# A change to a kernel

A Trainium2 kernel in Tile. Each change is traced through the code before it is run; then its result is given, and at the end why.

## The inputs

The reference program's inputs, by name, type and shape:

~~~text
x: float32 [3750, 256]
src: int32 [60000]
dst: int32 [60000]
edge_type_8: int32 [60000]
L0_gnn_conv_weights: float32 [8, 4, 256, 64]
L0_gnn_attn_l: float32 [8, 4, 64]
L0_gnn_attn_r: float32 [8, 4, 64]
L0_gnn_h_bias: float32 [256]
L0_ffn_attention_mask: float32 [8, 1, 1, 512]
L0_ffn_wr: float32 [256, 1]
L0_ffn_br: float32 [1]
L0_ffn_w1: float32 [256, 1024]
L0_ffn_b1: float32 [1024]
L0_ffn_w2: float32 [1024, 256]
L0_ffn_b2: float32 [256]
L1_gnn_W: float32 [256, 256]
L1_gnn_att_src: float32 [4, 64]
L1_gnn_att_dst: float32 [4, 64]
L1_gnn_bias: float32 [256]
L1_ffn_Wr: float32 [256, 8]
L1_ffn_br: float32 [8]
L1_ffn_W1: float32 [8, 256, 512]
L1_ffn_b1: float32 [8, 512]
L1_ffn_W2: float32 [8, 512, 256]
L1_ffn_b2: float32 [8, 256]
L1_ffn_gamma: float32 [256]
L1_ffn_beta: float32 [256]
L2_gnn_Wq: float32 [256, 256]
L2_gnn_bq: float32 [256]
L2_gnn_Wk: float32 [256, 256]
L2_gnn_bk: float32 [256]
L2_gnn_Wv: float32 [256, 256]
L2_gnn_bv: float32 [256]
L2_gnn_Wskip: float32 [256, 256]
L2_gnn_bskip: float32 [256]
L2_gnn_gamma: float32 [256]
L2_gnn_beta: float32 [256]
L2_ffn_gate_w: float32 [256, 8]
L2_ffn_gate_b: float32 [8]
L2_ffn_w1: float32 [8, 256, 1024]
L2_ffn_b1: float32 [8, 1024]
L2_ffn_w2: float32 [8, 1024, 256]
L2_ffn_b2: float32 [8, 256]
L3_gnn_W1: float32 [256, 256]
L3_gnn_b1: float32 [256]
L3_gnn_W2: float32 [256, 256]
L3_gnn_b2: float32 [256]
L3_gnn_a: float32 [1]
L3_ffn_gate_w: float32 [256, 16]
L3_ffn_gate_b: float32 [16]
L3_ffn_w1: float32 [16, 256, 512]
L3_ffn_b1: float32 [16, 512]
L3_ffn_w2: float32 [16, 512, 256]
L3_ffn_b2: float32 [16, 256]
L3_ffn_gamma: float32 [256]
L3_ffn_beta: float32 [256]
~~~

## The kernel

This version passes the check below. Parts that the changes do not touch are left out, as marked.

~~~python
# ... lines 1 to 3 stand in the diff
import concourse.bass as bass
import concourse.tile as tile
from concourse import mybir
from concourse.bass import ds
from concourse.masks import make_identity
F32 = mybir.dt.float32
BF16 = mybir.dt.bfloat16
I32 = mybir.dt.int32
U32 = mybir.dt.uint32
AF = mybir.ActivationFunctionType
ALU = mybir.AluOpType
AX = mybir.AxisListType
ET = mybir.EngineType
PSUM = bass.MemoryType.PSUM
DRAM = bass.MemoryType.DRAM
P = 128
N = 3750
NT = 30
NLAST = N - (NT - 1) * P
NP = NT * P
D = 256
E = 60000
EP, EC = 125, 480
NCH = 560
NB, BP = 5, 112
GC = 7
RB = 112
TD = 17
NV = TD + 1
SPLIT = 5
JS = 5
NQ = NV + SPLIT + JS
NCB = NQ * NT
CAPS = (90, 38, 30, 25, 23, 21, 19, 18, 17, 16, 15, 15, 14, 14, 13, 13, 12,
        12, 12, 11, 11, 11, 11, 10, 10, 10, 10, 10, 10, 3)
TILE_OF = [t for t, n in enumerate(CAPS) for _ in range(n)]
# ... lines 40 to 43 left out
HS = NT // 2
BIG = 1.0e30
TINY = 1.0e-37
PAD_KEY = 4096
PAD_LOC = 1024.0
def flat(ap, pat="p a b -> p (a b)"):
    return ap.rearrange(pat)
class Gnn:
    AHEAD = 2
    def __init__(self, tc, ins, out):
        self.tc, self.nc, self.ins, self.out = tc, tc.nc, ins, out
# ... lines 55 to 60 left out
    def pools(self, stack, **spec):
        got = []
        for name, bufs in spec.items():
            if bufs < 0:
                got.append(stack.enter_context(self.tc.tile_pool(name=name, bufs=-bufs, space=PSUM)))
            else:
                got.append(stack.enter_context(self.tc.tile_pool(name=name, bufs=bufs)))
        return got
    def regs(self, row, engine, max_val):
        _, vals = self.nc.values_load_multi_w_load_instructions(
            row, engines=[engine], min_val=0, max_val=max_val,
            skip_runtime_bounds_check_because="bounded by how the row is built on chip")
        return vals
    def load_w(self, pool, w, name):
        t = pool.tile([P, w.shape[0] // P, w.shape[1]], F32, name=name)
        self.nc.sync.dma_start(t, w.rearrange("(c p) n -> p c n", p=P))
        return t
    def load_row(self, pool, v, name, parts=P):
        t = pool.tile([parts, v.shape[0]], F32, name=name)
        self.nc.sync.dma_start(t, v.partition_broadcast(parts))
        return t
    def ln_stats(self, pool, src, name):
        nc = self.nc
        mv = pool.tile([P, NT, 2], F32, name=name + "_mv")
        rstd = pool.tile([P, NT], F32, name=name + "_rstd")
        st = pool.tile([P, NT, 6], F32, name=name + "_st")
# ... lines 87 to 92 left out
    def row_stats(self, mv, st, src, t):
        self.nc.vector.bn_stats(st, src[:, t, :])
        self.nc.vector.bn_aggr(mv[:, t, :], st)
# ... lines 96 to 98 left out
    def x_stats(self):
        mv = self.kept([P, NT, 2], F32, "x_mv")
        rstd = self.kept([P, NT], F32, "x_rstd")
        return mv, rstd
    def normed(self, out, src, stats, t):
        mv, rstd = stats
        self.nc.vector.tensor_scalar(out, src[:, t, :], mv[:, t, 0:1], rstd[:, t:t + 1],
                                     op0=ALU.subtract, op1=ALU.mult)
    def transposed(self, out, src, pp):
        ps = pp.tile([P, 2, P], F32, name="xT_ps")
# ... lines 109 to 119 left out
    def scatter(self, table, idx, src, group):
        inst = self.nc.gpsimd.indirect_dma_start(
            out=table, out_offset=bass.IndirectOffsetOnAxis(ap=idx, axis=0), in_=src, in_offset=None)
        self.tc.declare_no_dep(inst.ins, group=group, reason="scatters to different rows")
        self.tc.add_to_no_dep_group(group, inst.ins)
# ... lines 125 to 130 left out
        self.dram = stack.enter_context(self.tc.tile_pool(name="dram", bufs=1, space=DRAM))
        c = self.const
        self.ident = c.tile([P, P], F32, name="ident")
        make_identity(nc, self.ident)
        self.iota = c.tile([P, P], F32, name="iota")
        nc.gpsimd.iota(self.iota, pattern=[[1, P]], base=0, channel_multiplier=0,
                       allow_small_or_imprecise_dtypes=True)
        self.iota_p = c.tile([P, 1], F32, name="iota_p")
        nc.gpsimd.iota(self.iota_p, pattern=[[0, 1]], base=0, channel_multiplier=1,
                       allow_small_or_imprecise_dtypes=True)
        self.eps = c.tile([P, 1], F32, name="eps")
# ... lines 142 to 144 left out
        self.before = c.tile([P, P], F32, name="before")
        nc.vector.tensor_scalar(self.before, self.iota, self.iota_p, None, op0=ALU.is_gt)
        self.after = c.tile([P, P], F32, name="after")
        nc.vector.tensor_scalar(self.after, self.iota, self.iota_p, None, op0=ALU.is_lt)
# ... lines 149 to 163 left out
        ps = pp.tile([P, 2, P], F32, name="bin_ps")
# ... lines 165 to 176 left out
        end = pool.tile([parts, nb], F32, name="bin_end")
# ... lines 178 to 187 left out
        nc.gpsimd.iota(ids, pattern=[[1, n]], base=0, channel_multiplier=0,
                       allow_small_or_imprecise_dtypes=True)
        acc = pool.tile([1, n], F32, name="ct_acc")
# ... lines 191 to 193 left out
        nc.vector.tensor_scalar(out, acc, float(top), None, op0=ALU.min)
    def counting_sort(self, keep, rec, key_op, nb, tab, name, pad_rec=None):
        nc = self.nc
        row = keep.tile([EP, EC], I32, name=name + "_row")
# ... lines 198 to 230 left out
                slot = pool.tile([EP, EC], I32, name="slot")
                nc.vector.tensor_copy(slot, pos)
                hi = pool.tile([EP, EC], I32, name="hi")
# ... lines 234 to 236 left out
        group = self.new_group()
# ... lines 238 to 242 left out
        lo = pool.tile(list(key.shape), I32, name=name + "_lo")
        nc.vector.tensor_scalar(lo, key, 127, None, op0=ALU.bitwise_and)
        hi = pool.tile(list(key.shape), I32, name=name + "_hi")
        nc.vector.tensor_scalar(hi, key, 12, None, op0=ALU.arith_shift_right)
        nc.vector.scalar_tensor_tensor(out, hi, PAD_LOC, lo, op0=ALU.mult, op1=ALU.add)
# ... lines 248 to 281 left out
    def block_places(self, tab):
        nc = self.nc
        self.put_dram = self.dram.tile([EP, 2, EC], I32, name="put_dram")
        with ExitStack() as st:
# ... lines 286 to 292 left out
            T, S = new("T"), new("S")
# ... lines 294 to 386 left out
        nc.gpsimd.iota(ids, pattern=[[bp, nb]], base=0, channel_multiplier=1,
                       allow_small_or_imprecise_dtypes=True)
        ge = pool.tile([bp, nb, NT], F32, name=nm + "ge")
# ... lines 390 to 400 left out
        first, last = got
        nc.vector.scalar_tensor_tensor(first, ids, float(P), first, op0=ALU.mult, op1=ALU.add)
        nc.vector.tensor_scalar(first, first, float(E), None, op0=ALU.min)
# ... lines 404 to 406 left out
        at = pool.tile([bp, nb], I32, name=nm + "first2")
        nc.vector.tensor_scalar(at, first, 2.0, None, op0=ALU.mult)
# ... lines 409 to 420 left out
        nc.vector.tensor_scalar(kT, kT, float(PAD_KEY), None, op0=ALU.add)
# ... lines 422 to 436 left out
                junk = work.tile([EP, EC], F32, name="junk")
# ... lines 438 to 465 left out
            g0 = pool.tile([P, NCH], I32, name="g0")
# ... lines 467 to 471 left out
            self.g0_dram = self.dram.tile([P, NCH], I32, name="g0_dram")
# ... lines 473 to 517 left out
    def segments(self, pool, pp, kT, dT):
        nc = self.nc
        S = 3 * P + 1
# ... lines 521 to 532 left out
        last = self.dram.tile([NCH + 1], F32, name="key_last")
# ... lines 534 to 547 left out
        for H in (4, 8):
            B = RB // H
# ... lines 550 to 571 left out
    def dst_onehot(self, pool, c0):
        nc = self.nc
        rows = pool.tile([P, GC * P], BF16, name="rows")
        nc.sync.dma_start(rows, self.dl_dram[c0 * P:(c0 + GC) * P].partition_broadcast(P))
        t = pool.tile([P, GC * P], F32, name="ohT")
        nc.vector.tensor_scalar(t, rows, self.iota_p, None, op0=ALU.is_equal)
        return t
    def heads(self, pool, H):
        nc, B = self.nc, RB // H
# ... lines 581 to 589 left out
        same = pool.tile([RB, RB], F32, name="hd_same")
        nc.vector.tensor_scalar(same, hr, hc, None, op0=ALU.is_equal)
# ... lines 592 to 596 left out
    def attention(self, acc, table, idx, row, W, H, select, logits, with_max=False):
        nc = self.nc
        B, DH = RB // H, D // H
        C = 2 * B + 1
        S = 3 * P + 1
# ... lines 602 to 614 left out
                        gt = gp.tile([P, GC, wide], F32, name="gt")
# ... lines 616 to 669 left out
                    less = sp.tile([RB, H], F32, name="less")
# ... lines 671 to 674 left out
                    fac = sp.tile([P, H], F32, name="fac")
# ... lines 676 to 683 left out
        nc, DH = self.nc, D // H
        for i, gt in enumerate(gts):
# ... lines 686 to 706 left out
    def sum_to_nodes(self, acc, table, idx, loc, ct, width, finish, G=5, bufs=3):
# ... lines 708 to 715 left out
                    gt = gp.tile([P, G, width], F32, name="gt")
# ... lines 717 to 729 left out
        nc, ins = self.nc, self.ins
        R, H, DH = 8, 4, 64
        RH = R * H
# ... lines 733 to 752 left out
                xn = xp.tile([P, D], F32, name="xn")
                self.normed(xn, self.x, stats, t)
                xT = xp.tile([P, 2, P], F32, name="xT")
# ... lines 756 to 772 left out
        nc, R, H = self.nc, 8, 4
        self.feat = self.dram.tile([NP * R, D + H], F32, name="l0_feat")
        self.er_dram = self.dram.tile([P, NT * R * H], F32, name="l0_er_dram")
        with ExitStack() as st:
            pool, = self.pools(st, l0er=1)
            er = pool.tile([P, NT, R * H], F32, name="l0_er")
            def beside():
                self.over = self.edges.tile([EP, 1], F32, name="over")
                self.chunks_by_dst(tab, CAPS)
                self.block_places(tab)
# ... lines 783 to 785 left out
        nc, ins = self.nc, self.ins
        R, H, DH = 8, 4, 64
        RH = R * H
        feat = self.feat
# ... lines 790 to 794 left out
                er = tp.tile([P, NT, RH], F32, name="l0_er")
                nc.sync.dma_start(flat(er), self.er_dram)
                g0 = tp.tile([P, NCH], I32, name="g0")
                nc.sync.dma_start(g0, self.g0_dram)
                typ = tp.tile([P, NCH], I32, name="typ")
                nc.vector.tensor_scalar(typ, g0, 7, None, op0=ALU.bitwise_and)
                toh = tp.tile([P, NCH, R], F32, name="toh")
                nc.vector.tensor_tensor(toh, typ.unsqueeze(2).to_broadcast([P, NCH, R]),
                                        self.iota[:, :R].unsqueeze(1).to_broadcast([P, NCH, R]), ALU.is_equal)
                def select(c, tiles):
                    ohT = self.dst_onehot(ohp, c)
                    ps = pp.tile([P, GC, RH], F32, name="er_ps")
                    for j in range(GC):
                        nc.tensor.matmul(ps[:, j, :], ohT[:, j * P:(j + 1) * P],
                                         flat(er[:, ds(tiles[j], 1), :]), start=True, stop=True)
                    return c, ps
                def logits(out, gt, sel):
                    c, ps = sel
                    s = wp.tile([P, GC, R, H], F32, name="sel")
                    nc.vector.tensor_tensor(s, ps.rearrange("p g (r h) -> p g r h", r=R),
                                            toh[:, c:c + GC].unsqueeze(3).to_broadcast([P, GC, R, H]), ALU.mult)
                    l = wp.tile([P, GC, H], F32, name="l")
                    nc.vector.tensor_reduce(l, s.rearrange("p g r h -> p g h r"), AX.X, ALU.add)
                    nc.vector.tensor_tensor(l, l, gt[:, :, D:D + H], ALU.add)
                    nc.vector.scalar_tensor_tensor(out, l, 0.2, l, op0=ALU.mult, op1=ALU.max)
# ... lines 820 to 973 left out
                    def select(c, tiles):
                        ohT = self.dst_onehot(ohp, c)
                        ps = pp.tile([P, GC, H], F32, name="ad_ps")
                        for j in range(GC):
                            nc.tensor.matmul(ps[:, j, :], ohT[:, j * P:(j + 1) * P],
                                             node[:, ds(tiles[j], 1), :H].rearrange("p a h -> p (a h)"),
                                             start=True, stop=True)
                        return ps
                    def logits(out, gt, ps):
                        l = wp.tile([P, GC, H], F32, name="l")
                        nc.vector.tensor_tensor(l, ps, gt[:, :, D:D + H], ALU.add)
                        nc.vector.scalar_tensor_tensor(out, l, 0.2, l, op0=ALU.mult, op1=ALU.max)
# ... lines 986 to 1015 left out
    def l1_ffn(self):
        nc, ins = self.nc, self.ins
        X, F, T = 8, 512, 3
# ... lines 1019 to 1158 left out
                    def select(c, tiles):
                        ohT = self.dst_onehot(ohp, c)
                        ps = pp.tile([P, GC + 1, D], F32, name="q_ps")
                        for j in range(GC):
                            nc.tensor.matmul(ps[:, j, :], ohT[:, j * P:(j + 1) * P],
                                             flat(q[:, ds(tiles[j], 1), :]), start=True, stop=True)
                        return ps
                    def logits(out, gt, ps):
                        k = gt[:, :, D:]
                        nc.vector.tensor_tensor(k, k, ps[:, :GC], ALU.mult)
                        nc.vector.tensor_reduce(out, k.rearrange("p g (h d) -> p g h d", h=H), AX.X, ALU.add)
# ... lines 1170 to 1327 left out
    def l2_ffn(self, entry):
        nc, ins = self.nc, self.ins
        X, F = 8, 1024
# ... lines 1331 to 1333 left out
        ROWS = CCH * P
        with ExitStack() as st:
# ... lines 1336 to 1363 left out
            with ExitStack() as st2:
                ep, xp, pp, tp = self.pools(st2, f2e=2, f2w=2, f2p=-2, f2tp=-2)
                half = ROWS // 2
                for x in range(X):
                    w1 = self.load_w(ep, ins["L2_ffn_w1"][x], "f2_w1")
                    w2 = self.load_w(ep, ins["L2_ffn_w2"][x], "f2_w2")
                    b1 = ep.tile([P, FC], F32, name="f2_b1")
                    nc.sync.dma_start(b1, ins["L2_ffn_b1"][x].rearrange("(c p) -> p c", p=P))
                    b2 = self.load_row(ep, ins["L2_ffn_b2"][x], "f2_b2")
                    xT = xp.tile([P, 2, ROWS], F32, name="xT")
# ... lines 1374 to 1377 left out
                    hT = xp.tile([P, FC, ROWS], F32, name="hT")
                    for f in range(FC):
                        for q in range(2):
# ... lines 1381 to 1384 left out
                            nc.scalar.activation(hT[:, f, q * half:(q + 1) * half], ps, AF.Relu,
                                                 bias=b1[:, f:f + 1], scale=1.0)
                    for c in range(CCH):
# ... lines 1388 to 1390 left out
                        nc.vector.tensor_tensor(y, ps, b2, ALU.add)
                        r0 = x * ROWS + c * P
                        nc.sync.dma_start(ytab[r0:r0 + P], y)
            with ExitStack() as st2:
                cp, wp = self.pools(st2, f2c=1, f2o=2)
                G, FMAX = 5, 3.4028234663852886e38
                fill = {}
                for v in (0.0, 1e4, -1e4):
                    fill[v] = cp.tile([P, G, D], F32, name=f"fill{len(fill)}")
                    nc.vector.memset(fill[v], v)
                for t0 in range(0, NT, G):
                    y = wp.tile([P, G, D], F32, name="yg")
                    for j in range(G):
                        self.gather(y[:, j, :], ytab, back[:, t0 + j:t0 + j + 1])
                    nc.vector.tensor_tensor(y, y, wt[:, t0:t0 + G].unsqueeze(2).to_broadcast([P, G, D]), ALU.mult)
                    bad = wp.tile([P, G, D], F32, name="bad", bufs=3)
                    nc.vector.tensor_tensor(bad, y, y, ALU.not_equal)
                    nc.vector.copy_predicated(y, bad.bitcast(I32), fill[0.0])
                    for op, lim, v in ((ALU.is_gt, FMAX, 1e4), (ALU.is_lt, -FMAX, -1e4)):
                        bad = wp.tile([P, G, D], F32, name="bad", bufs=3)
# ... lines 1411 to 1416 stand in the diff
        with ExitStack() as outer:
            keep, = self.pools(outer, l3=1)
            self.load_by_src(keep)
            stats = self.ln_stats(keep, self.x, "l3")
            a = self.load_row(keep, ins["L3_gnn_a"], "l3_a")
            inv = {}
            W = D + 1
            acc = keep.tile([P, NT + 1, W], F32, name="l3_accu")
            def ones(gt, c0, g):
                nc.scalar.copy(gt[:, :, D], self.ones[:, :g])
            def inverse(name):
                r = keep.tile([P, NT], F32, name="l3_" + name)
                has = keep.tile([P, NT], F32, name="l3_has" + name)
                nc.vector.tensor_scalar(has, acc[:, :NT, D], 0.0, None, op0=ALU.is_gt)
                nc.vector.tensor_scalar(r, acc[:, :NT, D], 1.0, None, op0=ALU.max)
                nc.vector.reciprocal(r, r)
# ... lines 1433 to 1482 left out
    def l3_ffn(self, entry):
        nc, ins = self.nc, self.ins
        X, F, K = 16, 512, 2
# ... lines 1486 to 1488 left out
        with ExitStack() as st:
# ... lines 1490 to 1589 left out
            T = 3
            wp, pp = self.pools(st, f3o=3, f3op=-3)
            for t0 in range(0, NT, T):
                y = wp.tile([P, T, D], F32, name="f3_yall")
                nc.sync.dma_start(y, xtab[t0 * P:(t0 + T) * P].rearrange("(t p) d -> p t d", p=P))
                mv, rstd = wp.tile([P, T, 2], F32, name="f3_ymv"), wp.tile([P, T], F32, name="f3_yr")
                for t in range(t0, t0 + T):
# ... lines 1597 to 1607 left out
                    bn = wp.tile([P, 6], F32, name="bn")
                    self.row_stats(mv, bn, y, t - t0)
                self.inverse_std(rstd, mv)
                for t in range(t0, t0 + T):
                    row, x = y[:, t - t0, :], self.x[:, t, :]
                    nc.vector.scalar_tensor_tensor(row, row, mv[:, t - t0, 0:1], gamma, op0=ALU.subtract, op1=ALU.mult)
                    nc.vector.scalar_tensor_tensor(x, row, rstd[:, t - t0:t - t0 + 1], x, op0=ALU.mult, op1=ALU.add)
                self.store(t0, t0 + T)
class Regular(Gnn):
    AHEAD = 3
    behind = None
    def dst_onehot(self, pool, c0):
        nc = self.nc
        rows = pool.tile([P, GC * P], BF16, name="rows")
        nc.sync.dma_start(rows, self.dl_dram[c0 * P:(c0 + GC) * P].partition_broadcast(P))
        t = pool.tile([P, GC * P], F32, name="ohT", bufs=2)
        nc.scalar.activation(t, rows, AF.Abs, bias=self.iota_p, scale=-1.0)
        nc.scalar.activation(t, t, AF.Relu, bias=self.ones[:, 0:1], scale=-1.0)
        return t
    def onehot(self, wp, c):
        nc = self.nc
        oh = wp.tile([P, GC, P], F32, name="oh")
        for j in range(GC):
            nc.scalar.activation(oh[:, j, :], self.iota, AF.Abs, bias=self.dloc[:, c + j:c + j + 1],
# ... lines 1632 to 1647 stand in the diff
            st.enter_context(self.tc.manual_schedule(engines={ET.DVE, ET.PE, ET.Activation, ET.Pool}))
            gts, sel, weights, batch = {}, {}, {}, {}
            def joins(k):
                return k > 0 and TILE_OF[k] == TILE_OF[k - 1]
            def starts(k):
                return k == len(TILE_OF) or k % B == 0 or not joins(k)
            def fetch(g):
                gts[g] = gp.tile([P, GC, wide], F32, name="gt")
                for j in range(GC):
                    k = g * GC + j
                    self.gather(gts[g][:, j, :row], table, idx[:, k:k + 1])
            def choose(g):
                sel[g] = select(g * GC, TILE_OF[g * GC:(g + 1) * GC])
            def make_logits(g):
                if g % NG == 0:
                    c0 = g * GC
# ... lines 1664 to 1666 left out
                    seg = sp.tile([RB, S], F32, name="seg_b")
# ... lines 1668 to 1692 left out
            def softmax_2(batch):
# ... lines 1694 to 1709 left out
                if joins(batch["c0"]):
                    al = sp.tile([RB, 1], F32, name="al")
                    nc.vector.scalar_tensor_tensor(al, xs[:, B:B + 1], mc[:, 0:1], ends[:, 2 * C:2 * C + 1],
                                                   op0=ALU.subtract, op1=ALU.mult)
                    nc.scalar.activation(al, al, AF.Exp)
                prev = sp.tile([RB, 1], F32, name="prev")
                nc.vector.tensor_copy(prev, mc[:, P - 1:])
                m = None
                if with_max:
                    nc.tensor.transpose(m_ps, mc, self.ident[:RB, :RB])
                    m = wp.tile([P, B, H], F32, name="m")
                    nc.vector.tensor_tensor(m, m_ps.rearrange("p (h b) -> p b h", h=H),
                                            self.is_last[:, batch["c0"]:batch["c0"] + B].unsqueeze(2)
                                            .to_broadcast([P, B, H]), ALU.mult)
                weights[batch["c0"] // B] = dict(w=w, m=m, al=al, ends=ends, bank=bank)
            def scale_rows(g):
                s, j0, gt = weights[g // NG], g % NG * GC, gts[g]
                wj = s["w"][:, j0:j0 + GC, :]
                rows = gt[:, :, :D].rearrange("p g (h d) -> p g h d", h=H)
                nc.vector.tensor_tensor(rows, rows, wj.unsqueeze(3).to_broadcast([P, GC, H, DH]), ALU.mult)
                nc.scalar.copy(gt[:, :, D:D + H], wj)
# ... lines 1731 to 1737 stand in the diff
                for j in range(GC):
                    k = g * GC + j
                    if starts(k):
                        if len(ready) == SUMS:
                            add()
# ... lines 1743 to 1749 stand in the diff
                nc.vector.tensor_scalar(at, self.iota[:RB], ends[:, 2 * C + 1:], None, op0=ALU.is_equal)
                less = sp.tile([RB, H], F32, name="less")
                nc.vector.scalar_tensor_tensor(less, sh, s["al"], sh, op0=ALU.mult, op1=ALU.subtract)
# ... lines 1753 to 1768 stand in the diff
                if g + 1 < ALL:
                    fetch(g + 1)
                new = g % NG == 0 and NG <= g < ALL + NG
# ... lines 1772 to 1774 left out
                if g < ALL:
                    make_logits(g)
                if g + 1 < ALL:
# ... lines 1778 to 1783 stand in the diff
                    k = g - NG
                    oh = self.onehot(wp, k * GC)
                    s = weights[k // NG]
                    first = k % NG == 0 and joins(k * GC)
                    if first:
                        f_ps = factor(s)
                    scale_rows(k)
                    while ready:
                        add()
                    if first:
# ... lines 1794 to 1799 stand in the diff
        nc = self.nc
        self.blocks = self.dram.tile([P * NCB, 1], I32, name="blocks")
        with ExitStack() as st:
            with ExitStack() as st2:
                wp, = self.pools(st2, none=1)
                none = wp.tile([P, NCB], I32, name="none")
                nc.gpsimd.memset(none, P)
# ... lines 1807 to 1830 stand in the diff
        got = pool.tile([P, K], I32, name="db_got")
        nc.sync.dma_start(got, self.blocks.rearrange("(p k) a -> p (k a)", p=P)[:, :K])
        part = pool.tile([P, K], I32, name="db_part")
        loc = [pool.tile([P, K], BF16, name=f"db_loc{i}") for i in range(2)]
        nc.vector.tensor_scalar(part, got, 255, None, op0=ALU.bitwise_and)
        nc.vector.tensor_copy(loc[0], part)
        nc.vector.tensor_scalar(part, got, 8, None, op0=ALU.arith_shift_right)
        nc.vector.tensor_scalar(part, part, 127, None, op0=ALU.bitwise_and)
# ... lines 1839 to 1844 stand in the diff
                ohs = []
                for q in sets:
                    k = q * NT + h * HS
                    pair = []
                    for i in range(2):
                        oh = wp.tile([P, P, HS], BF16, name=f"db_oh{i}")
                        nc.vector.tensor_tensor(oh, ids, loc[i][:, k:k + HS].unsqueeze(1)
# ... lines 1852 to 1869 stand in the diff
        with ExitStack() as outer:
            keep, sp, gp, wp, xp, pp, tp, ep = self.pools(outer, l3=1, l3s=4, l3g=5, l3w=2, l3x=2, l3p=-2, l3tp=-1,
                                                          l3ep=-2)
            stats = self.ln_stats(keep, self.x, "l3")
            a = self.load_row(keep, ins["L3_gnn_a"], "l3_a")
            w = [self.load_w(keep, ins[f"L3_gnn_W{i}"], f"l3_W{i}") for i in (1, 2)]
            bias = [self.load_row(keep, ins[f"L3_gnn_b{i}"], f"l3_b{i}") for i in (1, 2)]
            idx = dict(x=self.srci[:, SP0:], m=keep.tile([P, JS * NT], I32, name="l3_idxm"))
            loc = dict(x=self.dloc[:, SP0:], m=keep.tile([P, JS * NT], F32, name="l3_locm"))
            with ExitStack() as st:
                pool, = self.pools(st, l3i=1)
                got = pool.tile([P, JS * NT], I32, name="l3_got")
                nc.scalar.dma_start(got, self.blocks.rearrange("(p k) a -> p (k a)", p=P)[:, NCB - JS * NT:])
                part = pool.tile([P, JS * NT], I32, name="l3_part")
                nc.vector.tensor_scalar(part, got, 255, None, op0=ALU.bitwise_and)
                nc.vector.tensor_copy(loc["m"], part)
                nc.vector.tensor_scalar(part, got, 8, None, op0=ALU.arith_shift_right)
                nc.vector.tensor_scalar(idx["m"], part, -float(TD * P), 0.0, op0=ALU.add, op1=ALU.max)
            two, third = {}, {}
            for n, k in (("x", NT), ("m", TD)):
                two[n] = keep.tile([P, k, 2, D], BF16, name="l3_two" + n)
                third[n] = keep.tile([P, k, D + 2], BF16, name="l3_third" + n)
                nc.vector.memset(third[n][:, :, D:], 1.0)
            def split(n, t, v):
                hm, lo = two[n][:, t], third[n][:, t, :D]
# ... lines 1895 to 1899 left out
            def sums(n, blocks, table, cols):
                rows = []
                for c in range(0, len(cols), G):
                    some = cols[c:c + G]
                    gt = gp.tile([P, G, D + 1], F32, name="gt")
# ... lines 1905 to 1983 left out
            def last(t, v):
                nc.vector.tensor_tensor(v, v, bias[1], ALU.add)
                xn = xp.tile([P, D], F32, name="xn")
                self.normed(xn, self.x, stats, t)
                nc.vector.tensor_tensor(v, v, xn, ALU.add)
                prelu(v)
                nc.vector.tensor_tensor(self.x[:, t, :], self.x[:, t, :], v, ALU.add)
                self.enter(entry, t, xp, ep)
# ... lines 1992 to 2029 left out
~~~

## The check

Each version is built for the chip and then run in the instruction-level simulator with its race detector on. The run must end, and the outputs must be finite and agree with the reference within bounds. A version can fail by a data race, a semaphore race, a deadlock, NaN or inf, wrong values, a read of memory that it has not written, or a refusal by the build. The simulator fills memory that was never written with NaN and refuses most reads of bytes that still belong to an earlier tile. Tile gives a tile its slot at its first write; tiles of one tag take their slots in the order in which the code first writes them, while other ready work may be reordered; a deadlock over slots is found when the kernel is built. The race detector takes semaphore waits and drains, with what follows from them, as order. Queue order serves between TensorE's matmuls and transposes, except in the row-tile case below; on another engine it does not order a compute instruction's write after an earlier compute instruction's read, whatever the distance. It also counts as data races, when nothing orders them, two engines on one PSUM bank and 32-partition quadrant, reads included; two matmuls from different row tiles of one tiling mode into one bank and quadrant; and two Pool instructions in which different Q7 cores both read or both write the same 16 partitions, the cores being counted from each operand's start partition. A wait on an engine's compute instruction covers its earlier compute instructions. Most reads of SBUF or PSUM bytes last written under another tensor's name are refused, padding included.

## Change 1, to the kernel above

~~~diff
--- before.py
+++ after.py
@@ -1,3 +1,4 @@
+import itertools
 from contextlib import ExitStack
 import numpy as np
 import concourse.bacc as bacc
@@ -1411,6 +1412,9 @@
                         nc.vector.tensor_scalar(bad, y, lim, None, op0=op)
                         nc.vector.copy_predicated(y, bad.bitcast(I32), fill[v])
                     nc.vector.tensor_tensor(self.x[:, t0:t0 + G, :], self.x[:, t0:t0 + G, :], y, ALU.add)
+                    self.beside_l2_sums()
+    def beside_l2_sums(self):
+        pass
     def l3_gnn(self, entry):
         nc, ins = self.nc, self.ins
         xtab, mtab = (self.dram.tile([NP, D], F32, name="l3_" + n) for n in ("xt", "m"))
@@ -1632,16 +1636,18 @@
                                  scale=-1.0)
         nc.scalar.activation(flat(oh), flat(oh), AF.Relu, bias=self.ones[:, 0:1], scale=-1.0)
         return oh
-    def attention(self, acc, table, idx, row, W, H, select, logits, with_max=False):
+    def attention(self, acc, table, idx, row, W, H, select, logits, with_max=False, bufs=None, sums_bufs=None,
+                  done=None, steps=lambda n: None):
         nc = self.nc
         B, DH = RB // H, D // H
         C = 2 * B + 1
         S = 3 * P + 1
         NG = B // GC
-        SUMS = 4 if H == 4 else 2
+        SUMS = sums_bufs or (4 if H == 4 else 2)
         wide = max(row, W)
         with ExitStack() as st:
-            cp, gp, wp, sp, pt, pg = self.pools(st, at=1, atg=9 if H == 4 else 5, atw=2, ats=2, atp=-2, atsum=-SUMS)
+            cp, gp, wp, sp, pt, pg = self.pools(st, at=1, atg=bufs or (9 if H == 4 else 5), atw=2, ats=2,
+                                                  atp=-2, atsum=-SUMS)
             same, sb, sh = self.heads(cp, H)
             prev = sp.tile([RB, 1], F32, name="prev")
             nc.vector.memset(prev, 0.0)
@@ -1731,7 +1737,7 @@
                 if s["m"] is not None:
                     nc.scalar.copy(gt[:, :, D + H:D + 2 * H], s["m"][:, j0:j0 + GC, :])
                     nc.scalar.copy(gt[:, :, D + 2 * H], self.is_last[:, g * GC:(g + 1) * GC])
-            open_, ready = None, []
+            open_, ready, ring = None, [], None
             def sums(g, oh):
                 nonlocal open_
                 gt = gts.pop(g)
@@ -1743,7 +1749,7 @@
                         open_ = k, pg.tile([P, W], F32, name="sum_ps")
                     nc.tensor.matmul(open_[1], oh[:, j, :], gt[:, j, :W], start=starts(k), stop=starts(k + 1))
                     if starts(k + 1):
-                        ready.append(open_)
+                        ready.append((*open_, k + 1))
             def factor(s):
                 ends, f_ps = s["ends"], s["bank"][:, 2 * P - H:2 * P]
                 at = sp.tile([RB, P], F32, name="at_row")
@@ -1753,16 +1759,24 @@
                 nc.tensor.matmul(f_ps, at, less, start=True, stop=True)
                 return f_ps
             def add():
-                k, ps = ready.pop(0)
+                nonlocal ring
+                k, ps, end = ready.pop(0)
                 t = TILE_OF[k]
-                if not joins(k):
-                    nc.scalar.copy(acc[:, t, :], ps)
-                    return
-                fac = weights[k // B]["fac"]
-                for lo, n in ((0, D), (D, H)):
-                    a = acc[:, t, lo:lo + n].rearrange("p (h d) -> p h d", h=H)
-                    nc.vector.tensor_tensor(a, a, fac.unsqueeze(2).to_broadcast([P, H, n // H]), ALU.mult)
-                nc.vector.tensor_tensor(acc[:, t, :], acc[:, t, :], ps, ALU.add)
+                last = end == len(TILE_OF) or not joins(end)
+                if joins(k):
+                    out = acc[:, t, :] if done is None else ring
+                    fac = weights[k // B]["fac"]
+                    for lo, n in ((0, D), (D, H)):
+                        a = out[:, lo:lo + n].rearrange("p (h d) -> p h d", h=H)
+                        nc.vector.tensor_tensor(a, a, fac.unsqueeze(2).to_broadcast([P, H, n // H]), ALU.mult)
+                    nc.vector.tensor_tensor(out, out, ps, ALU.add)
+                elif done is None or not last:
+                    out = ring = acc[:, t, :] if done is None else wp.tile([P, W], F32, name="ring")
+                    nc.scalar.copy(out, ps)
+                else:
+                    out = ps
+                if done is not None and last:
+                    done(t, out)
             fetch(0)
             choose(0)
             for g in range(-(-ALL // NG) * NG + NG + 1):
@@ -1778,6 +1792,7 @@
                     choose(g + 1)
                 elif g + 1 == ALL and self.behind is not None:
                     self.behind()
+                steps(0)
                 if new:
                     softmax_2(full)
                 if NG <= g < ALL + NG:
@@ -1794,6 +1809,7 @@
                         s["fac"] = fac = sp.tile([P, H], F32, name="fac")
                         nc.vector.tensor_scalar(fac, f_ps, 1.0, None, op0=ALU.add)
                     sums(k, oh)
+                steps(1)
                 while g >= ALL + NG and ready:
                     add()
     def l01(self):
@@ -1807,24 +1823,207 @@
                 nc.sync.dma_start(self.blocks.rearrange("(p k) a -> p (k a)", p=P), none)
             pool, = self.pools(st, put=1)
             group = self.new_group()
-            def beside(gnn, c0, c1):
-                put = pool.tile([EP, 2, c1 - c0], I32, name=f"put{c0}")
-                self.behind = lambda: nc.vector.memset(put, 0)
-                gnn()
-                nc.gpsimd.dma_start(put, self.put_dram[:, :, c0:c1])
-                for c in range(c1 - c0):
-                    self.scatter(self.blocks, put[:, 0, c:c + 1], put[:, 1, c:c + 1], group)
-            beside(self.l0_gnn, 0, 320)
-            self.l0_ffn()
-            beside(self.l1_gnn, 320, EC)
+            def put(c0, c1):
+                rows = pool.tile([EP, 2, 320], I32, name="put")[:, :, :c1 - c0]
+                self.behind = lambda: nc.vector.memset(rows, 0)
+                def issue():
+                    nc.gpsimd.dma_start(rows, self.put_dram[:, :, c0:c1])
+                    for c in range(c1 - c0):
+                        self.scatter(self.blocks, rows[:, 0, c:c + 1], rows[:, 1, c:c + 1], group)
+                return issue
+            self.l0(put(0, 320))
+            issue = put(320, EC)
+            self.l1_gnn()
+            issue()
             self.l1_ffn()
             self.behind = None
+    def l0(self, behind):
+        nc, ins = self.nc, self.ins
+        R, H, DH = 8, 4, 64
+        RH = R * H
+        KEEP, T, FC = N // 2 - 1, 2, 8
+        HALF = NT * P // 2
+        ydram = self.dram.tile([NP, D], F32, name="f0_y")
+        with ExitStack() as st:
+            fp, = self.pools(st, f0=1)
+            row = fp.tile([P, NP], F32, name="f0_row")
+            col = fp.tile([P, NT], F32, name="f0_col")
+            rank = fp.tile([P, NT, 4], F32, name="f0_rank")
+            nc.vector.memset(rank, 0.0)
+            less = fp.tile([P, NT], F32, name="f0_less")
+            nc.vector.memset(less, 0.0)
+            junk = fp.tile([P, P], F32, name="f0_junk")
+            ge = fp.tile([P, HALF], BF16, name="f0_ge")
+            one = fp.tile([P, 1], BF16, name="f0_one")
+            nc.vector.memset(one, 1.0)
+            mv, rstd = fp.tile([P, NT, 2], F32, name="f0_mv"), fp.tile([P, NT], F32, name="f0_rstd")
+            xmv, _ = self.x_stats()
+            wp, hp, pp = self.pools(st, f0w=2, f0h=1, f0p=-1)
+            hbank, ybank, ebank = (pp.tile([P, 512], F32, name=n) for n in ("f0_hb", "f0_yb", "f0_eb"))
+            with ExitStack() as st2:
+                tp, ap, ohp = self.pools(st2, l0t=1, l0a=2, l0oh=self.AHEAD)
+                er = tp.tile([P, NT, RH], F32, name="l0_er")
+                nc.sync.dma_start(flat(er), self.er_dram)
+                g0 = tp.tile([P, NCH], I32, name="g0")
+                nc.sync.dma_start(g0, self.g0_dram)
+                w1 = self.load_w(fp, ins["L0_ffn_w1"], "f0_w1")
+                w2 = self.load_w(fp, ins["L0_ffn_w2"], "f0_w2")
+                b1 = fp.tile([P, FC], F32, name="f0_b1")
+                nc.sync.dma_start(b1, ins["L0_ffn_b1"].rearrange("(c p) -> p c", p=P))
+                b2 = self.load_row(fp, ins["L0_ffn_b2"], "f0_b2")
+                wr = self.load_w(fp, ins["L0_ffn_wr"], "f0_wr")
+                br = self.load_row(fp, ins["L0_ffn_br"], "f0_br")
+                hb = self.load_row(fp, ins["L0_gnn_h_bias"], "l0_hb")
+                wrb = fp.tile([P, 2, P], F32, name="f0_wrb")
+                nc.vector.tensor_copy(wrb, wr.to_broadcast([P, 2, P]))
+                toh = tp.tile([P, NCH, R], BF16, name="toh")
+                with ExitStack() as st3:
+                    typ = self.pools(st3, l0ty=1)[0].tile([P, NCH], I32, name="typ")
+                    nc.vector.tensor_scalar(typ, g0, 7, None, op0=ALU.bitwise_and)
+                    nc.vector.tensor_tensor(toh, typ.unsqueeze(2).to_broadcast([P, NCH, R]),
+                                            self.iota[:, :R].unsqueeze(1).to_broadcast([P, NCH, R]), ALU.is_equal)
+                def select(c, tiles):
+                    ohT = self.dst_onehot(ohp, c)
+                    ps = ebank[:, c // GC % 2 * 256:][:, :GC * RH].rearrange("p (g r) -> p g r", g=GC)
+                    for j in range(GC):
+                        nc.tensor.matmul(ps[:, j, :], ohT[:, j * P:(j + 1) * P], flat(er[:, ds(tiles[j], 1), :]),
+                                         start=True, stop=True)
+                    return c, ps
+                def logits(out, gt, sel):
+                    c, ps = sel
+                    s = ap.tile([P, GC, R, H], F32, name="sel")
+                    nc.vector.tensor_tensor(s, ps.rearrange("p g (r h) -> p g r h", r=R),
+                                            toh[:, c:c + GC].unsqueeze(3).to_broadcast([P, GC, R, H]), ALU.mult)
+                    l = ap.tile([P, GC, H], F32, name="l")
+                    nc.vector.tensor_reduce(l, s.rearrange("p g r h -> p g h r"), AX.X, ALU.add)
+                    nc.vector.tensor_tensor(l, l, gt[:, :, D:D + H], ALU.add)
+                    nc.vector.scalar_tensor_tensor(out, l, 0.2, l, op0=ALU.mult, op1=ALU.max)
+                nodes, ranks, products = [], [], []
+                hT = None
+                every = itertools.cycle((False, False, False, True))
+                def done(t, sums):
+                    rd = wp.tile([P, H], F32, name="rd")
+                    nc.vector.tensor_scalar(rd, sums[:, D:], TINY, None, op0=ALU.max)
+                    nc.vector.reciprocal(rd, rd)
+                    y = wp.tile([P, D], F32, name="fin", bufs=1)
+                    nc.vector.tensor_tensor(y.rearrange("p (h d) -> p h d", h=H),
+                                            sums[:, :D].rearrange("p (h d) -> p h d", h=H),
+                                            rd.unsqueeze(2).to_broadcast([P, H, DH]), ALU.mult)
+                    x = self.x[:, t, :]
+                    nc.vector.tensor_tensor(x, x, hb, ALU.add)
+                    nc.vector.tensor_tensor(x, x, y, ALU.add)
+                    bn = wp.tile([P, 6], F32, name="bn")
+                    self.row_stats(mv, bn, self.x, t)
+                    if t % T == T - 1:
+                        two = slice(t + 1 - T, t + 1)
+                        nc.scalar.activation(rstd[:, two], mv[:, two, 1], AF.Sqrt, bias=self.eps, scale=1.0)
+                        nodes.append((norm, t + 1 - T))
+                def norm(t0):
+                    nc.vector.reciprocal(rstd[:, t0:t0 + T], rstd[:, t0:t0 + T])
+                    xT = wp.tile([P, 2, T * P], F32, name="xT")
+                    then = []
+                    for i in range(T):
+                        xn = wp.tile([P, D], F32, name="xn")
+                        self.normed(xn, self.x, (mv, rstd), t0 + i)
+                        nc.vector.tensor_tensor(self.x[:, t0 + i, :], self.x[:, t0 + i, :], xn, ALU.add)
+                        then.append((turn, t0 + i, xn, xT))
+                    nodes[:0] = then + [(weigh, t0 + i, xT) for i in range(T)]
+                def turn(t, xn, xT):
+                    ps = ybank[:, t % 2 * D:][:, :D].rearrange("p (c n) -> p c n", c=2)
+                    for c in range(2):
+                        nc.tensor.transpose(ps[:, c, :], xn[:, c * P:(c + 1) * P], self.ident)
+                    nc.scalar.copy(xT[:, :, t % T * P:(t % T + 1) * P], ps)
+                    if t % T == T - 1:
+                        products.extend((hidden, xT, f) for f in range(FC))
+                        products.extend((outer, t + 1 - T + i, c) for i in range(T) for c in range(2))
+                def weigh(t, xT):
+                    ps, own = ybank[:, t % 2 * D:][:, :P], row[:, t * P:(t + 1) * P]
+                    for c in range(2):
+                        nc.tensor.matmul(ps, wrb[:, c, :], xT[:, c, t % T * P:(t % T + 1) * P],
+                                         start=(c == 0), stop=(c == 1))
+                    nc.vector.tensor_scalar(own, ps, br, None, op0=ALU.add)
+                    if t == NT - 1:
+                        nc.vector.memset(row[:, N:], -3.0e38)
+                    ranks.append((compare, t))
+                def compare(t):
+                    own, w = row[:, t * P:(t + 1) * P], col[:, t:t + 1]
+                    nc.vector.tensor_tensor(junk, own, self.ident, ALU.mult)
+                    nc.vector.tensor_reduce(w, junk, AX.X, ALU.add)
+                    nc.vector.tensor_scalar(junk, own, w, None, op0=ALU.is_gt, op1=ALU.add,
+                                            accum_out=rank[:, t, 0:1])
+                    nc.vector.scalar_tensor_tensor(junk, own, w, self.after, op0=ALU.is_equal, op1=ALU.mult,
+                                                   accum_out=rank[:, t, 1:2])
+                    for i, lo in enumerate(range(0, t * P, HALF)):
+                        hi = min(lo + HALF, t * P)
+                        nc.vector.tensor_scalar(ge[:, :hi - lo], row[:, lo:hi], w, None, op0=ALU.is_ge,
+                                                op1=ALU.add, accum_out=rank[:, t, 2 + i:3 + i])
+                        a, b = lo // P, hi // P
+                        ps = ebank[:, 2 * GC * RH + 32:2 * GC * RH + 32 + b - a]
+                        for u in range(a, b):
+                            nc.tensor.matmul(ps[:, u - a:u - a + 1], ge[:, (u - a) * P:(u - a + 1) * P], one,
+                                             start=True, stop=True)
+                        nc.vector.tensor_tensor(less[:, a:b], less[:, a:b], ps, ALU.add)
+                def hidden(xT, f):
+                    nonlocal hT
+                    if f == 0:
+                        hT = hp.tile([P, FC, T * P], F32, name="hT")
+                    ps = hbank[:, f % 2 * T * P:(f % 2 + 1) * T * P]
+                    for c in range(2):
+                        nc.tensor.matmul(ps, w1[:, c, f * P:(f + 1) * P], xT[:, c, :], start=(c == 0), stop=(c == 1))
+                    nc.scalar.activation(hT[:, f, :], ps, AF.Gelu_apprx_tanh, bias=b1[:, f:f + 1], scale=1.0)
+                def outer(t, c):
+                    ps = hbank[:, t % 2 * D:][:, :D]
+                    for f in range(c * FC // 2, (c + 1) * FC // 2):
+                        nc.tensor.matmul(ps, hT[:, f, t % T * P:(t % T + 1) * P], w2[:, f, :],
+                                         start=(f == 0), stop=(f == FC - 1))
+                    if c:
+                        y = wp.tile([P, D], F32, name="y")
+                        nc.vector.tensor_tensor(y, ps, b2, ALU.add)
+                        nc.sync.dma_start(ydram[t * P:(t + 1) * P], y)
+                def do(queue):
+                    if queue and not (queue is nodes and queue[0][0] is norm and len(products) > 2 * T + FC):
+                        f, *args = queue.pop(0)
+                        f(*args)
+                def steps(n):
+                    do(nodes)
+                    if next(every):
+                        do(ranks)
+                    for _ in range(1 + n):
+                        do(products)
+                self.attention(None, self.feat, g0, D + H, D + H, H, select, logits, bufs=8, sums_bufs=3,
+                               done=done, steps=steps)
+            behind()
+            while nodes or ranks or products:
+                for queue in (nodes, ranks, products, products):
+                    do(queue)
+            r = fp.tile([P, NT], F32, name="f0_r")
+            nc.vector.tensor_reduce(r, rank, AX.X, ALU.add)
+            later = fp.tile([P, NT], F32, name="f0_later")
+            nc.vector.tensor_scalar(later, self.iota[:, :NT], -float(P), float(P * (NT - 1)), op0=ALU.mult, op1=ALU.add)
+            nc.vector.tensor_tensor(later, later, less, ALU.subtract)
+            nc.vector.tensor_tensor(r, r, later, ALU.add)
+            wm = fp.tile([P, NT], F32, name="f0_wm")
+            nc.vector.scalar_tensor_tensor(wm, r, float(KEEP), col, op0=ALU.is_lt, op1=ALU.mult)
+            G = 3
+            gp, = self.pools(st, f0g=3)
+            for t0 in range(0, NT, G):
+                y = gp.tile([P, G, D], F32, name="f0_got")
+                nc.sync.dma_start(y, ydram[t0 * P:(t0 + G) * P].rearrange("(t p) d -> p t d", p=P))
+                for t in range(t0, t0 + G):
+                    nc.vector.scalar_tensor_tensor(self.x[:, t, :], y[:, t - t0, :], wm[:, t:t + 1], self.x[:, t, :],
+                                                   op0=ALU.mult, op1=ALU.add)
+                    bn = wp.tile([P, 6], F32, name="bn")
+                    self.row_stats(xmv, bn, self.x, t)
     def l2_ffn(self, entry):
         with ExitStack() as st:
-            pools = self.pools(st, dbk=1, dbw=2, dbp=-1)
+            self.work = self.dense_blocks(*self.pools(st, dbk=1, dbw=2, dbo=3, dbp=-1))
             super().l2_ffn(entry)
-            self.dense_blocks(*pools)
-    def dense_blocks(self, pool, wp, pp):
+            for _ in self.work:
+                pass
+    def beside_l2_sums(self):
+        for _ in range(2 * NV // (NT // 5)):
+            next(self.work, None)
+    def dense_blocks(self, pool, wp, op, pp):
         nc = self.nc
         self.adT, self.ad = (self.dram.tile([NV, P, NT * P], BF16, name=n) for n in ("adT", "ad"))
         K = (NV + SPLIT) * NT
@@ -1839,6 +2038,21 @@
         nc.vector.tensor_copy(loc[1], part)
         ids = pool.tile([P, P, HS], BF16, name="db_ids")
         nc.vector.tensor_copy(ids, self.iota.unsqueeze(2).to_broadcast([P, P, HS]))
+        ident = pool.tile([P, P], BF16, name="db_ident")
+        nc.vector.tensor_copy(ident, self.ident)
+        def half(out, name, products):
+            row = op.tile([P, HS, P], BF16, name="db_row" + name)
+            for b in range(0, HS, 4):
+                n = min(4, HS - b)
+                ps = pp.tile([P, 4, P], F32, name="db_ps" + name)
+                for j in range(n):
+                    some = products(b + j)
+                    for i, (lhsT, rhs) in enumerate(some):
+                        nc.tensor.matmul(ps[:, j, :], lhsT, rhs, start=(i == 0), stop=(i == len(some) - 1))
+                nc.scalar.copy(row[:, b:b + n, :], ps[:, :n, :])
+            nc.sync.dma_start(out, flat(row))
+            return row
+        last = None
         for v in range(NV):
             sets = (2 * v, 2 * v + 1) if v < SPLIT else (v + SPLIT,)
             for h in range(2):
@@ -1852,18 +2066,13 @@
                                                 .to_broadcast([P, P, HS]), ALU.is_equal)
                         pair.append(oh)
                     ohs.append(pair)
-                for i, (out, name) in enumerate(((self.adT, "T"), (self.ad, ""))):
-                    row = wp.tile([P, HS, P], BF16, name="db_row" + name)
-                    for b in range(0, HS, 4):
-                        n = min(4, HS - b)
-                        ps = pp.tile([P, 4, P], F32, name="db_ps" + name)
-                        for j in range(n):
-                            for q, pair in enumerate(ohs):
-                                nc.tensor.matmul(ps[:, j, :], pair[i][:, :, b + j], pair[1 - i][:, :, b + j],
-                                                 start=(q == 0), stop=(q == len(ohs) - 1))
-                        copy = nc.vector.tensor_copy if i else nc.scalar.copy
-                        copy(row[:, b:b + n, :], ps[:, :n, :])
-                    nc.sync.dma_start(out[v, :, h * HS * P:(h + 1) * HS * P], flat(row))
+                at = slice(h * HS * P, (h + 1) * HS * P)
+                row = half(self.adT[v, :, at], "T", lambda b: [(pair[0][:, :, b], pair[1][:, :, b]) for pair in ohs])
+                if last is not None:
+                    last()
+                last = lambda row=row, v=v, at=at: half(self.ad[v, :, at], "", lambda b: [(row[:, b, :], ident)])
+                yield
+        last()
     def l3_gnn(self, entry):
         nc, ins = self.nc, self.ins
         G = 5
~~~

### Trace

1. Hunks, in order.
- `import itertools`.
- A hook `beside_l2_sums` after each of the l2 sum trips.
- `attention` gains `bufs`, `sums_bufs`, `done` and `steps`. This touches tag `gt`, the `atsum` banks, and a new tile `ring` in `atw`.
- `ready` holds triples, `add` is rewritten, and `steps(0)` and `steps(1)` are called per trip.
- `l01`: two `put` tiles become one tag with one slot.
- New `l0`: pools `f0`, `f0w`, `f0h`, `f0p` (banks `hbank`, `ybank`, `ebank`), `l0t`, `l0a`, `l0oh`, `f0g`; ranks are built pairwise; `ydram`.
- `dense_blocks` becomes a generator. Its rows move to `dbo=3`, and `ad` is now made by transposing the `adT` row.

2. `add` with `done=None`. A start piece does `out = ring = acc[:, t, :]` and `nc.scalar.copy(out, ps)`. A joining piece scales `acc` and adds. These are the old operations, and `end` only decides `done`, so the l1 and l2 callers keep their result.

3. `add` with `done`, B=28.
- Tile 0 has 90 chunks, in pieces 0–27, 28–55, 56–83 and 84–89. The first has end=28, `joins(28)` is true, so `last` is false and `ring` is allocated and copied.
- The next two scale and add. The last, end=90, adds and calls `done(0, ring)`.
- Tile 1 starts at 90 and ends at 112 while tile 1 runs to 127, so it takes a second ring; `atw` has two slots and only one ring is live.
- A tile inside one batch passes `ps` itself. `done` reads it as `sums[:, D:]` and `sums[:, :D]`, one PSUM input per VectorE instruction, and both reads are emitted before the slot is needed again.
- Is `ring` ever read before it is written? A joining piece always follows a start piece with `last` false. No.

4. Slots of `sum_ps`, SUMS=3. `if len(ready) == SUMS: add()` leaves at most two ready before a new tile is opened, so three slots suffice. `fac` is set before `sums(k, oh)` of the batch's first group, and `while ready: add()` clears older pieces first.
`gt`: NG=4, and at trip g the live groups are g-4 to g+1, six, against `bufs=8`.

5. PSUM count: `f0p` has three one-bank tiles and `atsum` three. `atp` has bufs 2; its tag count is partly left out. The old H=8 call has q_ps of 8·256·4 = 8192 bytes, four banks, plus 2 sums, which leaves two for `atp`, so it has one tag. The total is 3+3+2 = 8. It fits.

6. `ebank` columns. `select` uses 0–223 and 256–479. `compare` uses 2·224+32 = 480 up to at most 495, since `HALF` is 1920 and b-a ≤ 15. No overlap. Every matmul there has start and stop, so cleared bits cost nothing. `choose(g+1)` comes after `make_logits(g)`, and writes the other half. PE writes and VectorE reads share one tile and bank; Tile orders same-bank accesses of two engines within a tensor, so no collision remains.

7. `hbank`: does a start in one half destroy an open group in the other? The Trainium skill (PSUM) states that a start clears the bits of the whole bank, not the data. `outer(t, 0)` runs f=0..3 and stays open until `outer(t, 1)` runs f=4..7. `products` is FIFO: eight `hidden`, then (t,0),(t,1),(t+1,0),(t+1,1). Only those two functions touch `hbank`, so nothing comes between the two halves. Work from `nodes` and `ranks` uses the other banks. In `ybank` each transpose pair and each `weigh` group is complete within one call. The suspicion closes on the queue order.

8. Slots under manual order.
- `xT` has two slots. It is first written in `turn` and read by `weigh` and `hidden`. `do` refuses `norm` while `len(products) > 12`; a pair adds 8+4 = 12. When `norm` for pair p+2 runs, at most pair p+1 is queued, so pair p's `hidden` calls are all emitted. `nodes[:0] =` puts turns and weighs ahead of any later `norm`, which covers `xn` and the `weigh` reads.
- `hT` has one slot, and the next f=0 follows the last `outer`.
- `y` waits only for a sync DMA; SP is outside the manual engines.
- The drain loop keeps calling `products`, so a refused `norm` becomes eligible. No cycle.

9. Rank arithmetic.
- Inside a tile: greater values, plus equal ones with `self.after` (column < partition, thus earlier).
- Earlier tiles: `row >= w`, so ties count.
- Later tiles: `ge.T @ one` gives, for earlier j, how many later elements it is ≥ to; `later` = 128·(29-u) minus `less`.
- Trip t=0: no earlier tiles. t=15: one slice, 0–1919. t=29: slices 0–1919 and 1920–3711, a..b = 15..29, rank columns 2 and 3. All four columns start at `memset(rank, 0.0)` and `less` at zero.
- Padding: `memset(row[:, N:], -3.0e38)` precedes `compare(29)`. Diagonal sums stay finite, and ranks of padding are above KEEP=1874, so `wm` is a zero.
- 0/1 in bf16 with FP32 sums is exact. Every partition's `row` value comes from identical stationary columns, so ties are consistent.
- Legality: accumulations land in F32 `rank`; bf16 `ge` is only the elementwise output.

10. `TILE_OF`: CAPS sums to 524 and the groups need 75·7 = 525. The padding lines are left out. `select` indexes `er[:, ds(tiles[j], 1), :]` with 30 tiles, so a pad tile is at most 29 and `done` stays inside `self.x`.

11. `done` and the end. mv and rstd of a pair are written before `norm` takes the reciprocal. `ydram` is a Tile DRAM tile, so its reads wait. `xmv` is filled for every t; the `x_rstd` tile is not written here. Its readers and the inversion for l1 are left out, and nothing printed shows a stale read.

12. `put`. The first slice is memset through `behind`, filled and scattered after attention; the second `tile()` follows that. Its memset in l1 waits for 320 scatters already issued ahead on Pool, with no cycle. Only columns :160 are written and only those are read.

13. `dense_blocks`. 36 yields against 6 trips × 6 `next` calls; the final `for` runs the trailing `last()`. The one-hot pairs need two slots per tag and are now read only by the `T` half, emitted before the next allocation. `last` binds `row=row`; the next row takes another of three slots before the old one is read. `row.T @ ident` gives oh1ᵀ·oh0, which is what `ad` was. Counts are small integers, exact in bf16. Banks are still two.

14. Space. Within `l0`, `fp` adds about 40 KiB, with hT and the work tiles under 20 KiB more; `acc`, one `gt` and half of `toh` go. The resident total cannot be formed, nor can that of l2, which grows by about 8 KiB.

15. Weighing: no certain fault was found. The riskiest accesses are the split `hbank` group, closed by the FIFO `products`, and the `xT` slot, closed by `len(products) > 2 * T + FC`. What remains open is space and the unseen user of `x_rstd`. The forecast is a pass.

Verdict before the run: it passes the check (chance of passing: 75 in 100).

### Result

The version passed the check. It also gave the right result on a Trainium2 chip.

## Why change 1 passed

A near version deadlocked:

~~~text
DeadlockException: Deadlock detected!
Tile f0_got_77899 (needed by I-77900, InstDMACopy from kernel.py::2009) is waiting for a slot of tag 'f0_got' (without tag= or offset=, a tile's tag is its name) of pool 'f0g' (bufs=3); all of that tag's slots are held by f0_got_77857, f0_got_77871, f0_got_77885.
Tile xn_76264 (needed by I-76265, InstTensorScalarPtr from kernel.py::105) is waiting for a slot of tag 'xn' (without tag= or offset=, a tile's tag is its name) of pool 'f0w' (bufs=2); all of that tag's slots are held by xn_76197, xn_76200.
If the tiles on a line above must be live at the same time, raise bufs= for their tag or give some of them another tag.
[cut]
~~~

From that version to this one (the hunks that bear on the fault; 3 others are left out):

~~~diff
--- before.py
+++ after.py
@@ -1919,24 +1922,21 @@
                     nc.vector.reciprocal(rstd[:, t0:t0 + T], rstd[:, t0:t0 + T])
                     xT = wp.tile([P, 2, T * P], F32, name="xT")
+                    then = []
                     for i in range(T):
                         xn = wp.tile([P, D], F32, name="xn")
                         self.normed(xn, self.x, (mv, rstd), t0 + i)
                         nc.vector.tensor_tensor(self.x[:, t0 + i, :], self.x[:, t0 + i, :], xn, ALU.add)
-                        nodes.append((turn, t0 + i, xn, xT))
-                    for i in range(T):
-                        nodes.append((weigh, t0 + i, xT))
-                    for i in range(T):
-                        nodes.append((compare, t0 + i))
+                        then.append((turn, t0 + i, xn, xT))
+                    nodes[:0] = then + [(weigh, t0 + i, xT) for i in range(T)]
                 def turn(t, xn, xT):
-                    ps = ybank[:, D:].rearrange("p (c n) -> p c n", c=2)
+                    ps = ybank[:, t % 2 * D:][:, :D].rearrange("p (c n) -> p c n", c=2)
                     for c in range(2):
                         nc.tensor.transpose(ps[:, c, :], xn[:, c * P:(c + 1) * P], self.ident)
                     nc.scalar.copy(xT[:, :, t % T * P:(t % T + 1) * P], ps)
                     if t % T == T - 1:
-                        hT = hp.tile([P, FC, T * P], F32, name="hT")
-                        products.extend((hidden, xT, hT, f) for f in range(FC))
-                        products.extend((outer, t + 1 - T + i, hT, c) for i in range(T) for c in range(2))
+                        products.extend((hidden, xT, f) for f in range(FC))
+                        products.extend((outer, t + 1 - T + i, c) for i in range(T) for c in range(2))
                 def weigh(t, xT):
-                    ps, own = ybank[:, D:D + P], row[:, t * P:(t + 1) * P]
+                    ps, own = ybank[:, t % 2 * D:][:, :P], row[:, t * P:(t + 1) * P]
                     for c in range(2):
                         nc.tensor.matmul(ps, wrb[:, c, :], xT[:, c, t % T * P:(t % T + 1) * P],
@@ -1945,4 +1945,5 @@
                     if t == NT - 1:
                         nc.vector.memset(row[:, N:], -3.0e38)
+                    ranks.append((compare, t))
                 def compare(t):
                     own, w = row[:, t * P:(t + 1) * P], col[:, t:t + 1]
@@ -1978,21 +1982,19 @@
                         nc.sync.dma_start(ydram[t * P:(t + 1) * P], y)
                 def do(queue):
-                    f, *args = queue.pop(0)
-                    f(*args)
+                    if queue and not (queue is nodes and queue[0][0] is norm and len(products) > 2 * T + FC):
+                        f, *args = queue.pop(0)
+                        f(*args)
                 def steps(n):
-                    if nodes and (n or nodes[0][0] is not compare):
-                        do(nodes)
+                    do(nodes)
+                    if next(every):
+                        do(ranks)
                     for _ in range(1 + n):
-                        if products:
-                            do(products)
+                        do(products)
                 self.attention(None, self.feat, g0, D + H, D + H, H, select, logits, bufs=8, sums_bufs=3,
                                done=done, steps=steps)
             behind()
-            while nodes or products:
-                if nodes:
-                    do(nodes)
-                for _ in range(2):
-                    if products:
-                        do(products)
+            while nodes or ranks or products:
+                for queue in (nodes, ranks, products, products):
+                    do(queue)
             r = fp.tile([P, NT], F32, name="f0_r")
             nc.vector.tensor_reduce(r, rank, AX.X, ALU.add)
~~~

The new `l0` could most easily have broken on slot order for `xn`, which has two slots in `f0w`. One `norm` call fills both and reads each once for its residual add; the last reads are in `turn`, so every `turn` of a pair must be emitted before the next `norm`. The line that keeps this is `nodes[:0] = then + [(weigh, t0 + i, xT) for i in range(T)]`.

The near version used `nodes.append((turn, t0 + i, xn, xT))`. It also kept `compare` in the same queue and held it back with `if nodes and (n or nodes[0][0] is not compare)`. Two `norm` entries could therefore queue up together, and the second then ran before the first pair's turns. The message names `xn_76264` waiting at a `normed` write, with `xn_76197` and `xn_76200` held. That fits this order. The exact cycle is likely: VectorE stops at that write, while TensorE's fixed order holds earlier work that needs VectorE before the releasing transposes. The `f0_got` wait is likely a consequence downstream.

`len(products) > 2 * T + FC` (12) likewise protects the two `xT` slots. Its removal alone was not run.

The deciding rule comes from the code and the message: two slots, first written in code order, with manual schedule on.

The trace in hindsight. Step 8 decided it: it named `nodes[:0]` as covering `xn`, and its count of 8+4 = 12 against `2 * T + FC` holds. Recounted and right are CAPS at 524, `ebank` columns 480 to 494, 36 yields against 6·6 calls, `f0` near 39.7 KiB and the l2 growth of 7.75 KiB.

Step 5 (tags in `atp`, the `q_ps` pool), step 10 (75 groups, the padding tile), step 11 (readers of `x_rstd`) and step 14 (resident space) rested on left-out lines. The pass in the check settles that banks and space fit and that no stale read fails it. The correct result on the chip is a separate observation.

To carry over. When work is queued and emitted between the steps of a manually scheduled loop, check for each tag that the queue emits every reader of its old tiles before the next first write that needs their slots.
